# A change to a kernel

A Trainium2 kernel in raw Bass. Each change is traced through the code before it is run; then its result is given, and at the end why.

## The inputs

The reference program's inputs, by name, type and shape:

~~~text
L0_attn_a_x: float32 [2, 1024, 256]
L0_attn_a_Wq: float32 [256, 256]
L0_attn_a_Wk: float32 [256, 64]
L0_attn_a_Wv: float32 [256, 64]
L0_attn_a_Wo: float32 [256, 256]
L0_attn_a_b_out: float32 [256]
L0_attn_b_W_in: float32 [768, 256]
L0_attn_b_b_in: float32 [768]
L0_attn_b_W_out: float32 [256, 256]
L0_attn_b_b_out: float32 [256]
L0_ffn_Wr: float32 [256, 4]
L0_ffn_br: float32 [4]
L0_ffn_Wg: float32 [4, 256, 1024]
L0_ffn_Wu: float32 [4, 256, 1024]
L0_ffn_Wd: float32 [4, 1024, 256]
L1_attn_a_Wq: float32 [256, 256]
L1_attn_a_bq: float32 [256]
L1_attn_a_Wk: float32 [256, 256]
L1_attn_a_bk: float32 [256]
L1_attn_a_Wv: float32 [256, 256]
L1_attn_a_bv: float32 [256]
L1_attn_a_Wo: float32 [256, 256]
L1_attn_a_bo: float32 [256]
L1_attn_b_Wq: float32 [256, 256]
L1_attn_b_bq: float32 [256]
L1_attn_b_Wk: float32 [64, 256]
L1_attn_b_bk: float32 [64]
L1_attn_b_Wv: float32 [64, 256]
L1_attn_b_bv: float32 [64]
L1_attn_b_Wo: float32 [256, 256]
L1_attn_b_bo: float32 [256]
L1_ffn_gate_w: float32 [256, 8]
L1_ffn_w_gate: float32 [8, 256, 176]
L1_ffn_w_up: float32 [8, 256, 176]
L1_ffn_w_down: float32 [8, 176, 256]
L1_ffn_sw_gate: float32 [256, 352]
L1_ffn_sw_up: float32 [256, 352]
L1_ffn_sw_down: float32 [352, 256]
~~~

## The kernel

This version passes the check below. Parts that the changes do not touch are left out, as marked.

~~~python
from contextlib import ExitStack
import concourse.bass as bass
from concourse import mybir
ALU = mybir.AluOpType
ACT = mybir.ActivationFunctionType
AX_X = mybir.AxisListType.X
F32 = mybir.dt.float32
BF16 = mybir.dt.bfloat16
U32 = mybir.dt.uint32
P = 128
D = 256
FT = D // P
NB, SEQ = 2, 1024
NTOK = NB * SEQ
NT = NTOK // P
BT = SEQ // P
NG = NT // 4
LN_EPS = 1e-5
L1_TILES = 2 * NT + 8 - 1
RING = 3
GQ = 4
QK_COLS = D + D // GQ
# ... lines 23 to 30 left out
PARTS = 5
# ... lines 32 to 57 left out
class Core:
    def __init__(self, nc, ctx):
        self.nc, self.ctx, self.shared, self.counted = nc, ctx, {}, {}
        self.x = self.sb("x_res", [P, NT, D], F32)
        self.yn = self.sb("y_norm", [P, NT, D], F32)
        self.yt = self.sb("y_t", [P, FT, NTOK], F32)
        self.cx_pad = self.sb("ctx", [P, NT * D + D], F32)
        self.cx = self.cx_pad[:, 0:NT * D]
# ... lines 66 to 71 left out
        self.identf = self.sb("identf", [P, P], F32)
        self.identb = self.sb("identb", [P, P], BF16)
        self.minus = self.sb("minus_identb", [P, P], BF16)
        self.region = {"w": self.sb("region_w", [P, 24576], F32), "a": self.sb("region_a", [P, 11450], F32)}
        self.psum = ctx.enter_context(nc.psum_tensor("psum", [P, 8, 512], F32))
# ... lines 77 to 82 stand in the diff
    def sem(self, name):
        return self.ctx.enter_context(self.nc.semaphore(name))
    def shared_sem(self, name):
        if name not in self.shared:
            self.shared[name] = self.sem(name)
        return self.shared[name]
class Carve:
    def __init__(self, region, at=0):
        self.region, self.at = region, at
    def take(self, free, dt=F32, parts=P):
        n = 1
        for f in free:
            n *= f
        words = n if dt == F32 else (n + 1) // 2
        v = self.region[0:parts, self.at:self.at + words]
        self.at += words
        assert self.at <= self.region.shape[1], self.at
        if dt != F32:
            v = v.bitcast(dt)
        if len(free) == 2:
            v = v.rearrange("p (a b) -> p a b", a=free[0])
        if len(free) == 3:
            v = v.rearrange("p (a b c) -> p a b c", a=free[0], b=free[1])
        return v
def over(ap, axis, n):
    shape = list(ap.shape)
    return ap.unsqueeze(axis).to_broadcast(shape[:axis] + [n] + shape[axis:])
class Counted:
    def __init__(self, sem, base):
        self.sem, self.base = sem, base
    def at(self, n):
        return n + self.base if self.base else n
class Stage:
# ... lines 116 to 124 left out
    def finish_gpsimd(self, pool, g): pass
# ... lines 126 to 130 left out
class Start(Stage):
    def __init__(self, c, x, identf, identb):
        self.c, self.x_dram, self.identf, self.identb = c, x, identf, identb
        self.x_in = [c.sem(f"x_in{g}") for g in range(NG)]
        self.const_in = c.sem("const_in")
        self.consts = c.sem("consts_set")
        self.minus_set = c.sem("minus_set")
        self.zeros = c.cx_pad[:, NT * D:NT * D + D]
    def sync(self, sp):
# ... lines 140 to 142 left out
            sp.dma_start(c.x[:, 4 * g:4 * g + 4, :], x[:, 4 * g:4 * g + 4, :]).then_inc(self.x_in[g], 16)
        sp.dma_start(c.identf[:, :], self.identf).then_inc(self.const_in, 16)
        sp.dma_start(c.identb[:, :], self.identb).then_inc(self.const_in, 16)
    def zero_rows(self, sp):
        c = self.c
# ... lines 148 to 153 stand in the diff
        pool.memset(c.half[:, :], 0.5).then_inc(self.consts, 1)
        pool.memset(self.zeros, 0.0).then_inc(self.consts, 1)
        pool.wait_ge(self.consts, 3)
    def finish_vector(self, dve, g):
        dve.wait_ge(self.x_in[g], 16)
    def scalar(self, act):
        act.wait_ge(self.const_in, 32)
        act.activation(self.c.minus[:, :], self.c.identb[:, :], ACT.Copy, scale=-1.0).then_inc(self.minus_set, 1)
    def tensor(self, pe):
        pe.wait_ge(self.const_in, 32)
        pe.wait_ge(self.minus_set, 1)
class LayerNorm(Stage):
    def __init__(self, c, k, before):
        self.c, self.k, self.before = c, k, before
# ... lines 168 to 171 left out
        self.norm = c.shared_sem("ln_norm")
# ... lines 173 to 178 left out
    def normed(self, eng, t):
        eng.wait_ge(self.norm, NT * self.k + t + 1)
# ... lines 181 to 234 left out
class Project(Stage):
    def __init__(self, c, k, source, w, before):
        self.c, self.k, self.source, self.w, self.before = c, k, source, w, before
# ... lines 238 to 240 left out
        self.prod = c.shared_sem("project_prod")
        self.added = c.shared_sem("project_added")
# ... lines 243 to 289 left out
    def region_free(self, sp):
        sp.wait_ge(self.added, NT * (self.k + 1))
    def done(self, eng, g):
        eng.wait_ge(self.added, NT * self.k + 4 * g + 4)
class Attention(Stage):
    def __init__(self, c, name, ln, hd, w, wo, tables, bias, bias_out, mask_q, identb, side_loads, late_loads):
        self.c, self.ln, self.hd = c, ln, hd
        self.nkv = D // GQ // hd
        self.units = NB * self.nkv
        self.scale = float(hd) ** -0.5
# ... lines 300 to 324 left out
        self.rden = [r.take([4, GQ]) for _ in range(2)]
        yn, yt = Carve(c.yn.rearrange("p t d -> p (t d)")), Carve(c.yt[:, 0, :])
# ... lines 327 to 333 left out
        cx = Carve(c.cx)
        self.rot = [cx.take([QK_COLS]) for _ in range(2)]
# ... lines 336 to 345 left out
        (self.w_in, self.wo_in, self.q_in0, self.k_in0, self.q_in1, self.k_in1, self.prod, self.rotm, self.qk_done, self.v_done,
         self.turned, self.part1, self.less1, self.part2, self.less2, self.part3, *self.parts_out,
         self.pads, self.vp_in, self.ring, self.ring_done, self.m_neg, self.m_in0, self.m_in1,
         self.st, self.exp, self.masked, self.pv, self.acc_out, self.den, self.biased) = \
# ... lines 350 to 356 left out
            biased=NT)
# ... lines 358 to 374 left out
    def ring_places(self):
        places = [("max", 0, k) for k in range(8)] + [("turn_max", 0, 0)] + [("max", 0, k) for k in range(8, 12)]
        for u in range(self.units):
            order, last = self.order if u else self.first_order, u == self.units - 1
# ... lines 379 to 415 left out
    def sync(self, sp):
# ... lines 417 to 429 left out
        def load_copy(u, slot, at):
            q_in, k_in = (self.q_in1, self.k_in1) if at == self.max_at else (self.q_in0, self.k_in0)
            row = at
# ... lines 433 to 440 left out
        def load(u, slot):
            for at in reversed(self.copies):
                load_copy(u, slot, at)
# ... lines 444 to 447 left out
        for n in range(3 * NG):
            g, f = divmod(n, 3)
            b, at = divmod(512 * g, SEQ)
            rows = P if f < FT else QK_COLS - D
# ... lines 452 to 487 left out
        self.every_unit(sp, unit, ahead=2)
# ... lines 489 to 492 left out
    def gpsimd(self, pool):
# ... lines 494 to 503 left out
        for n, (rows, value) in enumerate(pads):
# ... lines 505 to 536 left out
        def unit(u, slot, left):
            first = isinstance(u, int) and u == 0
# ... lines 539 to 652 left out
    def scalar(self, act):
        c = self.c
        def part(n, i, ready, done):
            rows = P if n % 3 < FT else QK_COLS - D
            act.wait_ge(ready.sem, ready.at(n + 1))
            if i == 0 and n >= PARTS:
                stored = self.parts_out[n % PARTS]
# ... lines 660 to 692 left out
        def unit(u, slot, left):
            first = isinstance(u, int) and u == 0
            for s, (i, j, col) in enumerate(STEPS):
# ... lines 696 to 698 left out
                act.activation(self.p[col % P_RING][:, :, i % 4, :],
                               c.bank[ST_BANKS[s % 3]].rearrange("p (h t) -> p h t", h=GQ), ACT.Exp,
                               scale=self.scale).then_inc(self.exp.sem, 1)
# ... lines 702 to 707 left out
    def tensor(self, pe):
# ... lines 709 to 720 left out
        def turn(n):
            g, f = divmod(n, 3)
            rows = P if f < FT else QK_COLS - D
# ... lines 724 to 732 left out
        def less(n, i, part, done):
            rows = P if n % 3 < FT else QK_COLS - D
# ... lines 735 to 764 left out
        def max_scores(u, k, slot):
# ... lines 766 to 773 left out
            for b in range(2):
# ... lines 775 to 780 left out
                mm = pe.matmul(bank[:, 0:n], q, kp[lo_row:hi_row, lo:lo + n], start=True, stop=not diag,
                               skip_group_check=True)
                if diag and self.max_at:
                    pe.matmul(bank[:, n - P:n], self.ident_low[64:P], self.mq_low[64:P], start=False, stop=False,
                              skip_group_check=True)
                    mm = pe.matmul(bank[:, n - 64:n], c.identb[64:P, :], self.mq[64:P, 64:P], start=False, stop=True,
                                   skip_group_check=True)
                elif diag:
                    mm = pe.matmul(bank[:, n - P:n], c.identb[:, :], self.mq, start=False, stop=True,
                                   skip_group_check=True)
# ... lines 791 to 834 left out
        def unit(u, slot, left):
            first = u == 0
            order = self.first_order if first else self.order
            for s in range(len(STEPS)):
# ... lines 839 to 854 left out
                for late, col in order.values(s):
                    if not late:
                        values(u, col, slot, first)
                    elif not first:
# ... lines 859 to 866 left out
        for col, at in enumerate(self.order.values_at):
            if at >= len(STEPS):
                values(self.units - 1, col, (self.units - 1) % SLOTS, False)
        turn_out(self.units - 1, 1)
    def source(self, t, f):
        return self.c.cx[:, D * t + P * f:D * t + P * f + P]
    def finished(self, pe, g):
# ... lines 874 to 879 stand in the diff
        self.const = const
        assert experts * (NT + 1) <= 512 and self.tiles <= L1_TILES
        r, e = carve, experts
        late = Carve(c.region["a"], c.region["a"].shape[1] - 2 * top * NT)
        self.weight = [late.take([NT]) for _ in range(top)]
        self.placei = [late.take([NT]).bitcast(U32) for _ in range(top)]
# ... lines 886 to 890 left out
        self.hit = [t() for _ in range(top)]
# ... lines 892 to 895 left out
        self.lower = r.take([P], BF16)
        self.ones = r.take([P], BF16)
        self.edges = r.take([NT])
        self.numbers = r.take([self.tiles])
        self.over_edge = r.take([e, NT])
        self.shares = r.take([e])
        self.starts = r.take([e])
        self.start_rows = r.take([e])
        self.placef = r.take([NT])
        self.past = r.take([self.tiles, e - 1])
# ... lines 906 to 916 stand in the diff
        if self.dram_b is not None:
            sp.dma_start(self.b, self.dram_b.partition_broadcast(P)).then_inc(self.w_in.sem, 16)
        q = self.const
        for dst, src in ((self.lower, q["lower"]), (self.ones, q["ones"]),
                         (self.edges, q["edges"].partition_broadcast(P)),
                         (self.numbers, q["numbers"][0:self.tiles].partition_broadcast(P))):
            sp.dma_start(dst, src).then_inc(self.const_in.sem, 16)
    def w_loaded(self, eng):
        eng.wait_ge(self.w_in.sem, self.w_in.at(32 if self.dram_b is not None else 16))
    def gpsimd(self, pool):
        for e in range(self.e):
            pool.memset(self.order[:, e:e + 1], float(self.e - e)).then_inc(self.orders.sem, 1)
    def tensor(self, pe):
# ... lines 930 to 936 left out
        mm.then_inc(self.prod.sem, 1)
# ... lines 938 to 940 left out
        mm.then_inc(self.prod.sem, 1)
    def scalar(self, act):
        act.wait_ge(self.prod.sem, self.prod.at(1))
        act.activation(self.logits, self.c.bank[2][:, :], ACT.Copy).then_inc(self.logits_set.sem, 1)
        act.wait_ge(self.shifted.sem, self.shifted.at(1))
        act.activation(self.pr, self.z, ACT.Exp).then_inc(self.exp.sem, 1)
    def then(self, dve, ins):
        self.steps += 1
        ins.then_inc(self.step.sem, 1)
        dve.wait_ge(self.step.sem, self.step.at(self.steps))
    def choose(self, dve):
# ... lines 952 to 968 left out
        dve.wait_ge(self.orders.sem, self.orders.at(e))
# ... lines 970 to 985 left out
        dve.tensor_copy(self.hitb, self.eq if self.top == 2 else self.hit[0]).then_inc(self.hits.sem, 1)
    def count_before(self, pe):
        e, before = self.e, self.c.bank[3]
        pe.wait_ge(self.const_in.sem, self.const_in.at(64))
        pe.wait_ge(self.hits.sem, self.hits.at(1))
        pe.matmul(before[:, 0:NT * e], self.lower, self.hitb.rearrange("p t e -> p (t e)"), start=True, stop=False,
                  skip_group_check=True)
        pe.matmul(before[:, NT * e:NT * e + e], self.ones, self.hitb[:, NT - 1, :], start=False, stop=False,
                  skip_group_check=True)
        for t in range(NT - 1):
            mm = pe.matmul(before[:, e * (t + 1):e * (NT + 1)], self.ones, over(self.hitb[:, t, :], 1, NT - t),
                           start=False, stop=(t == NT - 2), skip_group_check=True)
        mm.then_inc(self.before.sem, 1)
    def find_places(self, dve):
        e = self.e
        then = self.then
        before = self.c.bank[3][:, 0:e * (NT + 1)].rearrange("p (t e) -> p t e", e=e)
        dve.wait_ge(self.const_in.sem, self.const_in.at(64))
# ... lines 1004 to 1010 stand in the diff
        then(dve, dve.tensor_scalar(self.start_rows, self.starts, float(P), None, ALU.mult))
        then(dve, dve.tensor_tensor(self.place, before[:, 0:NT, :], over(self.start_rows, 1, NT), ALU.add))
# ... lines 1013 to 1029 stand in the diff
                pool.indirect_dma_start(c.sorted[:, :],
                                        bass.IndirectOffsetOnAxis(ap=self.placei[k][:, t:t + 1], axis=0),
                                        c.yn[:, t, :], None).then_inc(self.scattered.sem, 16)
    def all_scattered(self, eng):
        eng.wait_ge(self.scattered.sem, self.scattered.at(16 * self.top * NT))
    def finish_gpsimd(self, pool, g):
        for t in range(4 * g, 4 * g + 4):
            for k in range(self.top):
                pool.indirect_dma_start(self.back[k][:, t, :], None, self.c.results[0:self.tiles * P, :],
                                        bass.IndirectOffsetOnAxis(ap=self.placei[k][:, t:t + 1], axis=0))\
# ... lines 1040 to 1046 stand in the diff
                                         in1=c.x[:, t, :], op0=ALU.mult, op1=ALU.add).then_inc(done.sem, 1)
            dve.wait_ge(done.sem, done.at(4 * g + 4))
    def done(self, eng, g):
        eng.wait_ge(self.added[-1].sem, self.added[-1].at(4 * g + 4))
# ... lines 1051 to 1065 stand in the diff
        self.wd = weights.wd.rearrange("p j d -> p (j d)")
        assert self.hidden == 1024
        r = carve
        self.y = r.take([D])
        self.yt = r.take([FT, P])
        self.g = r.take([self.hidden])
# ... lines 1072 to 1077 stand in the diff
            step(k, False, False)
        step(self.tiles - 1, False, True)
# ... lines 1080 to 1110 stand in the diff
            pe.wait_ge(self.y_in.sem, self.y_in.at(16 * (k + 1)))
            for f in range(FT):
                mm = pe.transpose(c.bank[6][:, P * f:P * f + P], self.y[:, P * f:P * f + P], c.identf[:, :])
            mm.then_inc(self.y_turned.sem, 1)
        def up(k):
            own = self.tile_owner(pe, k)
            pe.wait_ge(self.y_set.sem, self.y_set.at(k + 1))
            for half in range(2):
                for w, bank, done in ((self.wg, c.bank[half], self.gprod), (self.wu, c.bank[2 + half], self.uprod)):
                    for f in range(FT):
                        mm = pe.matmul(bank[:, :], self.yt[:, f, :],
                                       w[:, f, bass.ds(own * self.hidden + 512 * half, 512)],
# ... lines 1123 to 1131 left out
        def down(k, first):
            own = self.tile_owner(pe, k)
            pe.wait_ge(self.ht0.sem, self.ht0.at(k + 1))
            pe.wait_ge(self.ht1.sem, self.ht1.at(k + 1))
            if not first:
                pe.wait_ge(self.o_set.sem, self.o_set.at(k))
            last = self.hidden // P - 1
# ... lines 1139 to 1141 left out
            mm.then_inc(self.down.sem, 1)
        def step(k, first, last):
            up(k)
            if not last:
                turn_y(k + 1)
            if not first:
                down(k - 1, isinstance(k, int) and k == 1)
            turn_h(k)
        turn_y(0)
        step(0, True, False)
        step(1, False, False)
        with pe.Fori(2, self.tiles - 1) as k:
            step(k, False, False)
        step(self.tiles - 1, False, True)
        down(self.tiles - 1, False)
# ... lines 1157 to 1162 stand in the diff
                act.wait_ge(self.o_out.sem, self.o_out.at(16 * k))
            act.activation(self.o, c.bank[7][:, 0:D], ACT.Copy).then_inc(self.o_set.sem, 1)
        def step(k, first, last):
            for half in range(2):
                act.wait_ge(self.gprod.sem, self.gprod.at(2 * k + half + 1))
                act.activation(self.g[:, 512 * half:512 * half + 512], c.bank[half][:, :], ACT.Silu)\
                    .then_inc(self.silu.sem, 1)
            if not first:
                out(k - 1, isinstance(k, int) and k == 1)
            act.wait_ge(self.h_turned.sem, self.h_turned.at(2 * k + 1))
            act.activation(self.ht[:, 0:4, :].rearrange("p j t -> p (j t)"), c.bank[4][:, :], ACT.Copy)\
                .then_inc(self.ht0.sem, 1)
        step(0, True, False)
        step(1, False, False)
        with act.Fori(2, self.tiles - 1) as k:
            step(k, False, False)
        step(self.tiles - 1, False, True)
# ... lines 1180 to 1185 stand in the diff
            dve.wait_ge(self.y_turned.sem, self.y_turned.at(k + 1))
            dve.tensor_copy(self.yt.rearrange("p f t -> p (f t)"), c.bank[6][:, 0:D]).then_inc(self.y_set.sem, 1)
        def step(k, first, last):
            for half in range(2):
                at = slice(512 * half, 512 * half + 512)
                dve.wait_ge(self.uprod.sem, self.uprod.at(2 * k + half + 1))
                dve.wait_ge(self.silu.sem, self.silu.at(2 * k + half + 1))
                dve.tensor_tensor(self.h[:, at], c.bank[2 + half][:, :], self.g[:, at], ALU.mult)\
                    .then_inc(self.h_done.sem, 1)
            if not last:
                set_y(k + 1)
            dve.wait_ge(self.h_turned.sem, self.h_turned.at(2 * k + 2))
            dve.tensor_copy(self.ht[:, 4:8, :].rearrange("p j t -> p (j t)"), c.bank[5][:, :])\
                .then_inc(self.ht1.sem, 1)
        set_y(0)
        self.every_tile(dve, step)
class TopTwo(Routing):
    def __init__(self, c, ln, experts, weights, w, const, carve):
        tiles = 2 * NT + experts - 1
# ... lines 1205 to 1207 left out
        super().__init__(
            c, "top_two", ln, experts, 2, w, None, const, carve, y_in0=per_slot, y_in1=per_slot, y_in2=per_slot,
            y_turned=tiles, y_set=tiles, gu=tiles, silu=tiles, h_clear=RING, h_done=tiles, h_turned=tiles,
            ht_set=tiles, down=tiles, o_set=tiles, o_out0=per_slot, o_out1=per_slot, o_out2=per_slot, gathered0=128,
            gathered1=128, gathered2=128, gathered3=128, added1=NT, added2=NT, s_prod=n, s_silu=n, s_mul=n, s_down=n,
# ... lines 1213 to 1216 left out
        self.added = [added1, added2]
        self.y_in, self.o_out, self.gathered = [y_in0, y_in1, y_in2], [o_out0, o_out1, o_out2], [g0, g1, g2, g3]
        self.weights, self.hidden = weights, weights.hidden
        r = carve
        take = lambda free: [r.take(free) for _ in range(RING)]
# ... lines 1222 to 1230 left out
    def every_tile(self, eng, step):
        rounds = self.tiles // RING
        for j in range(RING):
            step(0, j, j, self.tiles - 1 - j)
        with eng.Fori(1, rounds - 1) as i:
            for j in range(RING):
                step(i, j, i * RING + j, RING)
        for j in range(RING):
            step(rounds - 1, j, (rounds - 1) * RING + j, RING - 1 - j)
    def later(self, i, j, n):
        return i + (j + n) // RING, (j + n) % RING, i * RING + (j + n)
    def sync(self, sp):
# ... lines 1243 to 1245 left out
        def load(j, k):
            sp.dma_start(self.y[j], c.sorted[bass.ds(k * P, P), :]).then_inc(self.y_in[j].sem, 16)
        def store(i, j, k):
            sp.wait_ge(self.o_set.sem, self.o_set.at(k + 1))
            sp.dma_start(c.results[bass.ds(k * P, P), :], self.o[j]).then_inc(self.o_out[j].sem, 16)
        def step(i, j, k, left):
            if left >= RING:
                sp.wait_ge(self.y_turned.sem, self.y_turned.at(k + 1))
                load(j, k + RING)
            if not (isinstance(k, int) and k < 2):
                store(*self.later(i, j, -2))
# ... lines 1257 to 1265 left out
    def region_free(self, eng):
        for slot in self.o_out:
            eng.wait_ge(slot.sem, slot.at(16 * (self.tiles // RING)))
# ... lines 1269 to 1276 left out
    def tensor(self, pe):
# ... lines 1278 to 1292 left out
        def shared_down(n):
# ... lines 1294 to 1298 left out
            for q in range(4):
                mm = pe.matmul(c.bank[4 + q // 2][:, D * (q % 2):D * (q % 2) + D], self.sh[n % 3][0:m, P * q:P * q + P],
                               w.sd[0:m, j, :], start=(j == 0 and q % 2 == 0), stop=(j == w.shared_tiles - 1),
                               skip_group_check=True)
# ... lines 1303 to 1323 left out
        def down(i, j, k):
# ... lines 1325 to 1331 left out
        def step(i, j, k, left):
            if left >= 2:
                turn_y(*self.later(i, j, 2))
            if left >= 1:
                up(*self.later(i, j, 1))
            turn_h(i, j, k)
            if not (isinstance(k, int) and k == 0):
                down(*self.later(i, j, -1))
# ... lines 1340 to 1349 left out
    def scalar(self, act):
# ... lines 1351 to 1366 left out
        def step(i, j, k, left):
            if left >= 1:
                silu(*self.later(i, j, 1))
            if not (isinstance(k, int) and k == 0):
                out(*self.later(i, j, -1))
# ... lines 1372 to 1379 left out
    def vector(self, dve):
# ... lines 1381 to 1400 left out
        def mul(i, j, k):
            dve.wait_ge(self.silu.sem, self.silu.at(k + 1))
            dve.tensor_tensor(self.h[j][:, 0:self.hidden], self.gu_bank[j][:, self.hidden:2 * self.hidden], self.g[j],
                              ALU.mult).then_inc(self.h_done.sem, 1)
        def step(i, j, k, left):
            if left >= 2:
                set_y(*self.later(i, j, 2))
            if left >= 1:
                mul(*self.later(i, j, 1))
            dve.wait_ge(self.h_turned.sem, self.h_turned.at(k + 1))
            dve.tensor_copy(self.ht[j].rearrange("p f t -> p (f t)"), self.ht_bank).then_inc(self.ht_set.sem, 1)
# ... lines 1412 to 1421 left out
class KeyedSum(Stage):
    def __init__(self, c, name, ln, w, bias, cos, sin, wo, bias_out):
        self.c, self.ln = c, ln
        self.dram = (w, bias, cos, sin, wo, bias_out)
        r = Carve(c.region["a"])
# ... lines 1427 to 1434 left out
        self.tb = [r.take([2, P]) for _ in range(2)]
        self.ws = [r.take([FT, D]) for _ in range(NB)]
        self.ones = r.take([1])
        self.ss = r.take([NT])
# ... lines 1439 to 1447 stand in the diff
                         (self.cos, cos.rearrange("(t p) n -> p t n", p=P)),
                         (self.sin, sin.rearrange("(t p) n -> p t n", p=P)),
                         (self.wo, wo.rearrange("(f p) n -> p f n", p=P)),
                         (self.bias_out, bias_out.partition_broadcast(P))):
            sp.dma_start(dst, src).then_inc(self.w_in, 16)
    def gpsimd(self, pool):
        c = self.c
        pool.wait_ge(self.w_in, 96)
        pool.memset(self.ones, 1.0).then_inc(self.one, 1)
        def rotated(t):
            pool.wait_ge(self.cosm, 2 * t + 2)
            pool.wait_ge(self.sinm, 4 * t + 4)
            for n, z in enumerate((c.cx[:, D * t:D * t + P], self.k[:, t, 0:P])):
                pool.tensor_tensor(z, self.ta[t % 2][:, n, :], self.tb[t % 2][:, n, :], ALU.add).then_inc(self.rot, 1)
        def root(b):
            s = slice(b * BT, b * BT + BT)
            pool.wait_ge(self.square, (b + 1) * BT)
            pool.tensor_tensor(self.norm[:, s], self.ss[:, s], c.half[:, s], ALU.pow).then_inc(self.root, 1)
        for t in range(NT):
            self.ln.normed(pool, t)
            pool.tensor_tensor(c.x[:, t, :], c.x[:, t, :], c.yn[:, t, :], ALU.add).then_inc(self.xy, 1)
# ... lines 1469 to 1474 left out
        for t in range(NT):
            pool.tensor_tensor(c.x[:, t, :], c.x[:, t, :], self.bias_out, ALU.add).then_inc(self.biased, 1)
    def tensor(self, pe):
        c = self.c
        pe.wait_ge(self.w_in, 96)
        for g in range(NG):
            self.ln.ready(pe, g)
            for t in range(4 * g, 4 * g + 4):
                if t >= 2:
                    pe.wait_ge(self.lin, 2 * (t - 1))
                    pe.wait_ge(self.v_done, t - 1)
# ... lines 1486 to 1489 left out
                mm.then_inc(self.prod, 1)
        pe.wait_ge(self.one, 1)
        for b in range(NB):
            pe.wait_ge(self.kv, (b + 1) * BT)
# ... lines 1494 to 1497 left out
            mm.then_inc(self.sums, 1)
    def scalar(self, act):
        c = self.c
        self.ln.ready(act, NG - 1)
        for t in range(NT):
            act.wait_ge(self.rot, 2 * t + 2)
            if t:
                act.wait_ge(self.square, t)
            act.activation(c.bank[6][:, 0:D], self.k[:, t, :], ACT.Square,
                           accum_out=self.ss[:, t:t + 1]).then_inc(self.square, 1)
    def vector(self, dve):
        c = self.c
        dve.wait_ge(self.w_in, 96)
        cx = c.cx[:, :].rearrange("p (t d) -> p t d", d=D)
# ... lines 1512 to 1521 stand in the diff
        for t in range(NT):
            kv, q = c.bank[2 * (t % 2)], c.bank[2 * (t % 2) + 1]
            bt = t % BT
            dve.wait_ge(self.prod, t + 1)
            dve.tensor_tensor(cx[:, t, :], q[:, 0:D], self.bias[:, 0:D], ALU.add).then_inc(self.lin, 1)
            dve.tensor_tensor(self.k[:, t, :], kv[:, 0:D], self.bias[:, D:2 * D], ALU.add).then_inc(self.lin, 1)
            dve.wait_ge(self.xy, t + 1)
            self.ln.ready(dve, t // 4)
            dve.tensor_tensor(c.yn[:, t, :], kv[:, D:2 * D], self.bias[:, 2 * D:3 * D], ALU.add).then_inc(self.v_done, 1)
            dve.wait_ge(self.lin, 2 * t + 2)
            if t >= 2:
                dve.wait_ge(self.rot, 2 * t - 2)
            a, b = self.ta[t % 2], self.tb[t % 2]
            sin = self.sin[:, bt, :].rearrange("p (n e) -> p n e", e=2)
            for n, z in enumerate((cx[:, t, 0:P], self.k[:, t, 0:P])):
                pair = z.rearrange("p (n e) -> p n e", e=2)
                bp = b[:, n, :].rearrange("p (n e) -> p n e", e=2)
                dve.tensor_tensor(a[:, n, :], z, self.cos[:, bt, :], ALU.mult).then_inc(self.cosm, 1)
                for e in range(2):
                    dve.tensor_tensor(bp[:, :, e], pair[:, :, 1 - e], sin[:, :, e], ALU.mult).then_inc(self.sinm, 1)
            if t == BT + 1:
                dve.wait_ge(self.v_done, BT)
                product(0)
        dve.wait_ge(self.v_done, NT)
        product(1)
        for b in range(NB):
            dve.wait_ge(self.sums, b + 1)
            for f in range(FT):
                dve.tensor_scalar(self.ws[b][:, f, :], self.wo[:, f, :], c.bank[4 + b][:, f:f + 1], None,
                                  ALU.mult).then_inc(self.scaled, 1)
        dve.wait_ge(self.biased, NT)
# ... lines 1553 to 1556 left out
    def finished(self, pe, g):
        if g == 0:
            pe.wait_ge(self.rot, 2 * NT)
            pe.wait_ge(self.scaled, NB * FT)
class LinearAttention(Stage):
    HEAD = 16
    EPS = 1e-6
    def __init__(self, c, name, ln, wq, wkv, bq, bkv, wo, bo, decay, block, member, at):
        self.c, self.ln = c, ln
# ... lines 1566 to 1573 left out
        self.decay = r.take([BT])
# ... lines 1575 to 1577 left out
        self.nh = P // self.HEAD
        self.bd = [r.take([FT, P + self.nh]) for _ in range(NB)]
        self.den = [r.take([FT, self.nh]) for _ in range(2)]
        self.rden = [r.take([FT, self.nh]) for _ in range(2)]
        self.k = r.take([NT, D])
        r = Carve(c.region["w"], at)
# ... lines 1584 to 1592 stand in the diff
                         (self.wkv, wkv.rearrange("(f p) n -> p f n", p=P)),
                         (self.wo, wo.rearrange("(f p) n -> p f n", p=P)), (self.bq, bq),
                         (self.bkv, bkv.partition_broadcast(P)), (self.bo, bo.partition_broadcast(P)),
                         (self.decay, decay), (self.block, block), (self.member, member)):
            sp.dma_start(dst, src).then_inc(self.w_in, 16)
    W_IN = 9 * 16
    def gpsimd(self, pool):
        c = self.c
        pool.wait_ge(self.w_in, self.W_IN)
        pool.memset(self.v[:, :, :, P:P + 1], 1.0).then_inc(self.one, 1)
        for t in range(NT):
            self.ln.normed(pool, t)
            pool.tensor_tensor(c.x[:, t, :], c.x[:, t, :], self.bo, ALU.add).then_inc(self.biased, 1)
    def tensor(self, pe):
        c, nh = self.c, self.nh
        pe.wait_ge(self.w_in, self.W_IN)
        for g in range(NG):
            self.ln.ready(pe, g)
            for o in range(FT):
                if g:
                    pe.wait_ge(self.q_done, FT * (g - 1) + o + 1)
# ... lines 1614 to 1616 left out
                mm.then_inc(self.qprod, 1)
            for t in range(4 * g, 4 * g + 4):
                if t >= 2:
                    pe.wait_ge(self.k_lin, t - 1)
                    pe.wait_ge(self.v_done, t - 1)
# ... lines 1622 to 1624 left out
                mm.then_inc(self.kvprod, 1)
        pe.wait_ge(self.one, 1)
# ... lines 1627 to 1635 left out
        for t in range(NT):
# ... lines 1637 to 1642 left out
            mm.then_inc(self.outp, 1)
    def scalar(self, act):
        c = self.c
        act.wait_ge(self.w_in, self.W_IN)
        for g in range(NG):
            for o in range(FT):
                act.wait_ge(self.qprod, FT * g + o + 1)
                act.activation(self.qt[:, o, 512 * g:512 * g + 512], c.bank[o][:, :], ACT.Relu,
                               bias=self.bq[:, o:o + 1]).then_inc(self.q_done, 1)
    def vector(self, dve):
        c, nh = self.c, self.nh
        dve.wait_ge(self.w_in, self.W_IN)
        halves = lambda z: z.rearrange("p (f e) -> p f e", f=FT)
        for t in range(NT):
            z = c.bank[2 + t % 2]
            dve.wait_ge(self.kvprod, t + 1)
            if t >= 2:
                dve.wait_ge(self.k_done, t - 1)
            dve.tensor_tensor(self.kt[t % 2], z[:, 0:D], self.bkv[:, 0:D], ALU.add).then_inc(self.k_lin, 1)
            dve.tensor_tensor(self.v[:, t, :, 0:P], halves(z[:, D:2 * D]), halves(self.bkv[:, D:2 * D]),
                              ALU.add).then_inc(self.v_done, 1)
            dve.wait_ge(self.k_lin, t + 1)
            dve.tensor_scalar(self.k[:, t, :], self.kt[t % 2], 0.0, self.decay[:, t % BT:t % BT + 1], ALU.max,
                              ALU.mult).then_inc(self.k_done, 1)
        for b in range(NB):
            dve.wait_ge(self.sums, b + 1)
            for f in range(FT):
                z = c.bank[4 + b][:, D * f:D * f + P + 1]
                dve.tensor_tensor(self.bd[b][:, f, 0:P], z[:, 0:P], self.block, ALU.mult).then_inc(self.bd_done, 1)
                dve.tensor_scalar(self.bd[b][:, f, P:P + nh], self.member, z[:, P:P + 1], None,
                                  ALU.mult).then_inc(self.bd_done, 1)
        for t in range(NT):
            z = c.bank[t % 4][:, 0:FT * (P + nh)].rearrange("p (f e) -> p f e", f=FT)
# ... lines 1676 to 1687 stand in the diff
        dve.wait_ge(self.biased, NT)
    def source(self, t, f):
        return self.c.cx[:, D * t + P * f:D * t + P * f + P]
    def finished(self, pe, g):
        pe.wait_ge(self.o_done, 4 * g + 4 if g else NT)
class Weights(Stage):
    def __init__(self, c, name, wg, wu, wd, hidden):
        self.c, self.hidden, self.dram = c, hidden, (wg, wu, wd)
        r = Carve(c.region["w"])
# ... lines 1697 to 1700 left out
    def sync(self, sp):
        for load in self.loads():
# ... lines 1703 to 1711 left out
class SharedWeights(Stage):
    def __init__(self, c, name, wgu, wd, sg, su, sd):
        self.ln = None
# ... lines 1715 to 1727 left out
    def rows(self, j):
# ... lines 1729 to 1754 left out
        self.c, self.out, self.before, self.out_done = c, out, before, c.sem("out_done")
# ... lines 1756 to 1767 left out
def build(nc, t, out):
    with ExitStack() as ctx:
# ... lines 1770 to 1774 left out
        last = [start]
# ... lines 1776 to 1918 left out
~~~

## The check

Each version is built for the chip and then run in the instruction-level simulator with its race detector on. The run must end, and the outputs must be finite and agree with the reference within bounds. A version can fail by a data race, a semaphore race, a deadlock, NaN or inf, wrong values, a read of memory that it has not written, or a refusal by the build. The simulator fills memory that was never written with NaN and refuses most reads of bytes that still belong to an earlier tile. The race detector takes semaphore waits and drains, with what follows from them, as order. Queue order serves between TensorE's matmuls and transposes, except in the row-tile case below; on another engine it does not order a compute instruction's write after an earlier compute instruction's read, whatever the distance. It also counts as data races, when nothing orders them, two engines on one PSUM bank and 32-partition quadrant, reads included; two matmuls from different row tiles of one tiling mode into one bank and quadrant; and two Pool instructions in which different Q7 cores both read or both write the same 16 partitions, the cores being counted from each operand's start partition. A wait on an engine's compute instruction covers its earlier compute instructions. Most reads of SBUF or PSUM bytes last written under another tensor's name are refused, padding included.

## Change 1, to the kernel above

~~~diff
--- before.py
+++ after.py
@@ -77,6 +77,8 @@
         self.bank = [self.psum[:, i, :] for i in range(8)]
         self.sorted = nc.dram_tensor("sorted_rows", [L1_TILES * P, D], F32, kind="Internal").ap()
         self.results = nc.dram_tensor("result_rows", [L1_TILES * P, D], F32, kind="Internal").ap()
+        self.tokens = nc.dram_tensor("token_rows", [P + NTOK, D], F32, kind="Internal").ap()
+        self.answers = nc.dram_tensor("answer_rows", [P + NTOK, D], F32, kind="Internal").ap()
         self.zeros_out = self.sem("zeros_out")
     def sb(self, name, shape, dt):
         return self.ctx.enter_context(self.nc.sbuf_tensor(name, shape, dt))
@@ -148,6 +150,7 @@
         sp.wait_ge(self.consts, 3)
         sp.dma_start(c.sorted.rearrange("(n p) d -> p n d", p=P), over(self.zeros, 1, c.sorted.shape[0] // P))\
             .then_inc(c.zeros_out, 16)
+        sp.dma_start(c.tokens[0:P, :], self.zeros).then_inc(c.zeros_out, 16)
     def gpsimd(self, pool):
         c = self.c
         pool.memset(c.mhalf[:, :], -0.5).then_inc(self.consts, 1)
@@ -874,6 +877,7 @@
         if g == 0:
             self.out_of_ring(pe, RING_UNIT * self.units - 1)
 class Routing(Stage):
+    by_tile = False
     def __init__(self, c, kind, ln, experts, top, w, bias, const, carve, **more):
         self.c, self.ln, self.e, self.top, self.dram_w, self.dram_b = c, ln, experts, top, w, bias
         self.tiles = top * NT + experts - 1
@@ -906,11 +910,12 @@
         self.ownerf = r.take([self.tiles])
         self.owner = r.take([self.tiles]).bitcast(U32)
         self.steps = 0
-        all_steps = 5 + 6 * top - 1 + (top - 1) + 7 + (e - 1) + 2 * top
+        all_steps = 5 + 6 * top - 1 + (top - 1) + 7 + (e - 1) + 2 * top + (5 if self.by_tile else 0)
         (self.w_in, self.const_in, self.prod, self.logits_set, self.step, self.shifted, self.exp, self.orders, self.hits, self.before,
          self.places, self.owners, self.scattered) = self.count(
             c, "routing", w_in=16 * (1 + (bias is not None)), const_in=64, prod=2, logits_set=1, step=all_steps, shifted=1, exp=1,
-            orders=e, hits=1, before=1, places=top, owners=1, scattered=16 * top * NT)
+            orders=e, hits=1, before=1, places=0 if self.by_tile else top, owners=1,
+            scattered=0 if self.by_tile else 16 * top * NT)
         self.more = self.count(c, kind, **more)
     def sync(self, sp):
         sp.dma_start(self.w, self.dram_w.rearrange("(f p) e -> p f e", p=P)).then_inc(self.w_in.sem, 16)
@@ -1004,7 +1009,7 @@
         dve.wait_ge(self.before.sem, self.before.at(1))
         then(dve, dve.tensor_tensor(self.over_edge, over(before[:, NT, :], 2, NT), over(self.edges, 1, e), ALU.is_gt))
         then(dve, dve.tensor_reduce(self.shares, self.over_edge, AX_X, ALU.add))
-        then(dve, dve.memset(self.starts, 0.0))
+        then(dve, dve.memset(self.starts, self.start_at))
         for k in range(1, e):
             then(dve, dve.tensor_tensor(self.starts[:, k:k + 1], self.starts[:, k - 1:k], self.shares[:, k - 1:k],
                                         ALU.add))
@@ -1013,17 +1018,20 @@
         for k in range(self.top):
             then(dve, dve.tensor_tensor(self.eq, self.place, self.hit[k], ALU.mult))
             then(dve, dve.tensor_reduce(self.placef, self.eq, AX_X, ALU.add))
-            dve.tensor_copy(self.placei[k], self.placef).then_inc(self.places.sem, 1)
-            if k + 1 < self.top:
-                dve.wait_ge(self.places.sem, self.places.at(k + 1))
+            self.placed(dve, k)
         then(dve, dve.tensor_tensor(self.past, over(self.numbers, 2, e - 1), over(self.starts[:, 1:e], 1, self.tiles),
                                     ALU.is_ge))
         then(dve, dve.tensor_reduce(self.ownerf, self.past, AX_X, ALU.add))
         dve.tensor_copy(self.owner, self.ownerf).then_inc(self.owners.sem, 1)
+    start_at = 0.0
+    def placed(self, dve, k):
+        dve.tensor_copy(self.placei[k], self.placef).then_inc(self.places.sem, 1)
+        if k + 1 < self.top:
+            dve.wait_ge(self.places.sem, self.places.at(k + 1))
     def scatter(self, pool):
         c = self.c
         pool.wait_ge(self.places.sem, self.places.at(self.top))
-        pool.wait_ge(c.zeros_out, 16)
+        pool.wait_ge(c.zeros_out, 32)
         for t in range(NT):
             self.ln.normed(pool, t)
             for k in range(self.top):
@@ -1040,7 +1048,7 @@
                     .then_inc(self.gathered[g].sem, 16)
     def finish_vector(self, dve, g):
         c = self.c
-        dve.wait_ge(self.gathered[g].sem, self.gathered[g].at(64 * self.top))
+        dve.wait_ge(self.gathered[g].sem, self.gathered[g].at(16 if self.by_tile else 64 * self.top))
         for k, done in enumerate(self.added):
             for t in range(4 * g, 4 * g + 4):
                 dve.scalar_tensor_tensor(out=c.x[:, t, :], in0=self.back[k][:, t, :], scalar=self.weight[k][:, t:t + 1],
@@ -1051,15 +1059,20 @@
     def tile_owner(self, pe, k):
         return pe.value_load(self.owner[0:1, bass.ds(k, 1)], min_val=0, max_val=self.e - 1)
 class Routed(Routing):
+    by_tile = True
+    start_at = -(P - 1) / (2 * P)
+    BIG = float(1 << 23)
     def __init__(self, c, ln, experts, weights, w, bias, const, carve):
         tiles = NT + experts - 1
         super().__init__(
             c, "routed", ln, experts, 1, w, bias, const, carve, y_in=16 * tiles, y_turned=tiles, y_set=tiles,
             gprod=2 * tiles, uprod=2 * tiles, silu=2 * tiles, h_done=2 * tiles, h_turned=2 * tiles, ht0=tiles,
-            ht1=tiles, down=tiles, o_set=tiles, o_out=16 * tiles, gathered0=64, gathered1=64, gathered2=64,
-            gathered3=64, added=NT)
+            ht1=tiles, down=tiles, o_set=tiles, o_out=16 * tiles, gathered0=16, gathered1=16, gathered2=16,
+            gathered3=16, added=NT, counters=4, stored=16 * NG, hot=4, tile_hot=3, found=2, rows_set=1)
         (self.y_in, self.y_turned, self.y_set, self.gprod, self.uprod, self.silu, self.h_done, self.h_turned,
-         self.ht0, self.ht1, self.down, self.o_set, self.o_out, *gathered, added) = self.more
+         self.ht0, self.ht1, self.down, self.o_set, self.o_out, g0, g1, g2, g3, added, self.counters,
+         self.stored, self.hot, self.tile_hot, self.found, self.rows_set) = self.more
+        gathered = [g0, g1, g2, g3]
         self.gathered, self.added, self.back = gathered, [added], [c.yn]
         self.weights, self.hidden = weights, weights.hidden // experts
         self.wg, self.wu = weights.wg, weights.wu
@@ -1072,6 +1085,63 @@
         self.h = r.take([self.hidden])
         self.ht = r.take([self.hidden // P, P])
         self.o = r.take([D])
+        r = Carve(c.cx)
+        self.lane_row = r.take([P], BF16)
+        self.lane_col = r.take([1])
+        self.first_row = r.take([NT])
+        self.numbers_big = r.take([tiles])
+        self.tile_big = r.take([NT])
+        self.tile_rows = r.take([NT])
+        self.lane = r.take([NT], BF16)
+        self.lane_hot = r.take([NT, P], BF16)
+        self.in_tile = r.take([NT, tiles], BF16)
+        self.row_parts = r.take([NT, 2 * tiles], BF16)
+        self.rowf = r.take([tiles])
+        self.row = r.take([tiles]).bitcast(U32)
+        self.counter_bank = c.bank[0]
+        self.row_bank = c.bank[1]
+    def count_up(self, pe):
+        pe.wait_ge(self.const_in.sem, self.const_in.at(64))
+        pe.matmul(self.counter_bank[:, 0:P], self.ones, self.lower, start=True, stop=False, skip_group_check=True)
+        pe.matmul(self.counter_bank[:, P:P + 1], self.lower, self.ones[:, 0:1], start=False, stop=True,
+                  skip_group_check=True).then_inc(self.found.sem, 1)
+    def set_counters(self, dve):
+        dve.wait_ge(self.found.sem, self.found.at(1))
+        dve.tensor_scalar(self.lane_row, self.counter_bank[:, 0:P], self.start_at * P, None, ALU.add)\
+            .then_inc(self.counters.sem, 1)
+        dve.tensor_copy(self.lane_col, self.counter_bank[:, P:P + 1]).then_inc(self.counters.sem, 1)
+        dve.wait_ge(self.const_in.sem, self.const_in.at(64))
+        dve.tensor_scalar(self.numbers_big, self.numbers, self.BIG, None, ALU.add).then_inc(self.counters.sem, 1)
+        dve.tensor_scalar(self.first_row, self.edges, float(P), None, ALU.add).then_inc(self.counters.sem, 1)
+        dve.wait_ge(self.counters.sem, self.counters.at(4))
+    def placed(self, dve, k):
+        then, tiles = self.then, self.tiles
+        then(dve, dve.tensor_scalar(self.tile_big, self.placef, 1.0 / P, self.BIG, ALU.mult, ALU.add))
+        then(dve, dve.tensor_scalar(self.tile_rows, self.tile_big, -self.BIG, -float(P), ALU.add, ALU.mult))
+        then(dve, dve.tensor_tensor(self.lane, self.tile_rows, self.placef, ALU.add))
+        dve.tensor_tensor(self.in_tile, over(self.tile_big, 2, tiles), over(self.numbers_big, 1, NT), ALU.is_equal)\
+            .then_inc(self.tile_hot.sem, 1)
+        for g in range(NG):
+            s = slice(4 * g, 4 * g + 4)
+            dve.tensor_tensor(self.lane_hot[:, s, :], over(self.lane[:, s], 2, P), over(self.lane_row, 1, 4),
+                              ALU.is_equal).then_inc(self.hot.sem, 1)
+            if g == 0:
+                dve.wait_ge(self.tile_hot.sem, self.tile_hot.at(1))
+                dve.tensor_tensor(self.row_parts[:, :, 0:tiles], self.in_tile, over(self.first_row, 2, tiles), ALU.mult)\
+                    .then_inc(self.tile_hot.sem, 1)
+        dve.wait_ge(self.found.sem, self.found.at(2))
+        then(dve, dve.tensor_scalar(self.rowf, self.row_bank[:, 0:tiles], self.lane_col, None, ALU.max))
+        then(dve, dve.tensor_tensor(self.rowf, self.row_bank[:, tiles:2 * tiles], self.rowf, ALU.add))
+        dve.tensor_copy(self.row, self.rowf).then_inc(self.rows_set.sem, 1)
+    def invert(self, pe):
+        tiles = self.tiles
+        pe.wait_ge(self.tile_hot.sem, self.tile_hot.at(3))
+        for t in range(NT):
+            if t % 4 == 0:
+                pe.wait_ge(self.hot.sem, self.hot.at(t // 4 + 1))
+            mm = pe.matmul(self.row_bank[:, 0:2 * tiles], self.lane_hot[:, t, :], self.row_parts[:, t, :],
+                           start=(t == 0), stop=(t == NT - 1))
+        mm.then_inc(self.found.sem, 1)
     def every_tile(self, eng, step):
         step(0, True, False)
         with eng.Fori(1, self.tiles - 1) as k:
@@ -1080,31 +1150,45 @@
     def sync(self, sp):
         super().sync(sp)
         c = self.c
-        self.all_scattered(sp)
-        def load(k):
-            sp.dma_start(self.y, c.sorted[bass.ds(k * P, P), :]).then_inc(self.y_in.sem, 16)
-        def store(k):
-            sp.wait_ge(self.o_set.sem, self.o_set.at(k + 1))
-            sp.dma_start(c.results[bass.ds(k * P, P), :], self.o).then_inc(self.o_out.sem, 16)
-        def step(k, first, last):
-            if not last:
-                sp.wait_ge(self.y_turned.sem, self.y_turned.at(k + 1))
-                load(k + 1)
-            if not first:
-                store(k - 1)
-        load(0)
-        self.every_tile(sp, step)
-        store(self.tiles - 1)
+        by_group = lambda rows, g: rows[P + 512 * g:P + 512 * g + 512, :].rearrange("(t p) d -> p t d", p=P)
+        for g in range(NG):
+            self.ln.normed(sp, 4 * g + 3)
+            sp.dma_start(by_group(c.tokens, g), c.yn[:, 4 * g:4 * g + 4, :]).then_inc(self.stored.sem, 16)
+        self.region_free(sp)
+        for g in range(NG):
+            sp.dma_start(c.yn[:, 4 * g:4 * g + 4, :], by_group(c.answers, g)).then_inc(self.gathered[g].sem, 16)
     def gpsimd(self, pool):
         super().gpsimd(pool)
-        self.scatter(pool)
+        c = self.c
+        def gather(k):
+            pool.indirect_dma_start(self.y, None, c.tokens[:, :],
+                                    bass.IndirectOffsetOnAxis(ap=self.row[:, k:k + 1], axis=0))\
+                .then_inc(self.y_in.sem, 16)
+        def scatter(k):
+            pool.wait_ge(self.o_set.sem, self.o_set.at(k + 1))
+            pool.indirect_dma_start(c.answers[:, :], bass.IndirectOffsetOnAxis(ap=self.row[:, k:k + 1], axis=0),
+                                    self.o, None).then_inc(self.o_out.sem, 16)
+        pool.wait_ge(c.zeros_out, 32)
+        pool.wait_ge(self.stored.sem, self.stored.at(16 * NG))
+        pool.wait_ge(self.rows_set.sem, self.rows_set.at(1))
+        gather(0)
+        for k in range(self.tiles):
+            if k + 1 < self.tiles:
+                pool.wait_ge(self.y_turned.sem, self.y_turned.at(k + 1))
+                gather(k + 1)
+            if k:
+                scatter(k - 1)
+        scatter(self.tiles - 1)
         self.region_free(pool)
+    def finish_gpsimd(self, pool, g): pass
     def region_free(self, eng):
         eng.wait_ge(self.o_out.sem, self.o_out.at(16 * self.tiles))
     def tensor(self, pe):
         super().tensor(pe)
         c = self.c
+        self.count_up(pe)
         self.count_before(pe)
+        self.invert(pe)
         self.weights.wait(pe)
         pe.wait_ge(self.owners.sem, self.owners.at(1))
         def turn_y(k):
@@ -1157,6 +1241,10 @@
     def scalar(self, act):
         super().scalar(act)
         c = self.c
+        act.wait_ge(self.counters.sem, self.counters.at(4))
+        act.wait_ge(self.tile_hot.sem, self.tile_hot.at(1))
+        act.activation(self.row_parts[:, :, self.tiles:2 * self.tiles], self.in_tile, ACT.Copy, scale=self.lane_col)\
+            .then_inc(self.tile_hot.sem, 1)
         def out(k, first):
             act.wait_ge(self.down.sem, self.down.at(k + 1))
             if not first:
@@ -1180,6 +1268,7 @@
         out(self.tiles - 1, False)
     def vector(self, dve):
         c = self.c
+        self.set_counters(dve)
         self.choose(dve)
         self.find_places(dve)
         def set_y(k):
@@ -1439,9 +1528,9 @@
         self.norm = r.take([NT])
         self.rnorm = r.take([NT])
         (self.w_in, self.prod, self.lin, self.v_done, self.cosm, self.sinm, self.rot, self.square, self.root,
-         self.floor, self.rec, self.kv, self.sums, self.scaled, self.xy, self.biased, self.one) = (
+         self.norm_step, self.kv, self.sums, self.scaled, self.xy, self.biased, self.one) = (
             c.sem(f"{name}_{n}") for n in
-            "w_in prod lin v_done cosm sinm rot square root floor rec kv sums scaled xy biased one".split())
+            "w_in prod lin v_done cosm sinm rot square root norm_step kv sums scaled xy biased one".split())
     def sync(self, sp):
         w, bias, cos, sin, wo, bias_out = self.dram
         for dst, src in ((self.w, w.rearrange("(f p) n -> p f n", p=P)), (self.bias, bias.partition_broadcast(P)),
@@ -1512,10 +1601,10 @@
         def product(b):
             s = slice(b * BT, b * BT + BT)
             dve.wait_ge(self.root, b + 1)
-            dve.tensor_scalar(self.norm[:, s], self.norm[:, s], 1e-12, None, ALU.max).then_inc(self.floor, 1)
-            dve.wait_ge(self.floor, b + 1)
-            dve.reciprocal(self.rnorm[:, s], self.norm[:, s]).then_inc(self.rec, 1)
-            dve.wait_ge(self.rec, b + 1)
+            dve.tensor_scalar(self.norm[:, s], self.norm[:, s], 1e-12, None, ALU.max).then_inc(self.norm_step, 1)
+            dve.wait_ge(self.norm_step, 2 * b + 1)
+            dve.reciprocal(self.rnorm[:, s], self.norm[:, s]).then_inc(self.norm_step, 1)
+            dve.wait_ge(self.norm_step, 2 * b + 2)
             for t in range(b * BT, b * BT + BT):
                 dve.scalar_tensor_tensor(out=self.k[:, t, :], in0=self.k[:, t, :], scalar=self.rnorm[:, t:t + 1],
                                          in1=c.yn[:, t, :], op0=ALU.mult, op1=ALU.mult).then_inc(self.kv, 1)
@@ -1584,9 +1673,9 @@
         self.v = r.take([NT, FT, P + 1])
         self.qt = r.take([FT, NTOK])
         (self.w_in, self.qprod, self.q_done, self.kvprod, self.k_lin, self.v_done, self.k_done, self.one,
-         self.sums, self.bd_done, self.outp, self.dn, self.rc, self.rd, self.o_done, self.biased) = (
+         self.sums, self.bd_done, self.outp, self.den_step, self.o_done, self.biased) = (
             c.sem(f"{name}_{n}") for n in
-            "w_in qprod q_done kvprod k_lin v_done k_done one sums bd_done outp dn rc rd o_done biased".split())
+            "w_in qprod q_done kvprod k_lin v_done k_done one sums bd_done outp den_step o_done biased".split())
     def sync(self, sp):
         wq, wkv, bq, bkv, wo, bo, decay, block, member = self.dram
         for dst, src in ((self.wq, wq.rearrange("(f p) n -> p f n", p=P)),
@@ -1676,12 +1765,12 @@
             den, rden = self.den[t % 2], self.rden[t % 2]
             decay = self.decay[:, t % BT:t % BT + 1]
             dve.wait_ge(self.outp, t + 1)
-            dve.tensor_scalar(den, z[:, :, P:P + nh], decay, self.EPS, ALU.mult, ALU.add).then_inc(self.dn, 1)
-            dve.wait_ge(self.dn, t + 1)
-            dve.reciprocal(rden, den).then_inc(self.rc, 1)
-            dve.wait_ge(self.rc, t + 1)
-            dve.tensor_scalar(den, rden, decay, None, ALU.mult).then_inc(self.rd, 1)
-            dve.wait_ge(self.rd, t + 1)
+            dve.tensor_scalar(den, z[:, :, P:P + nh], decay, self.EPS, ALU.mult, ALU.add).then_inc(self.den_step, 1)
+            dve.wait_ge(self.den_step, 3 * t + 1)
+            dve.reciprocal(rden, den).then_inc(self.den_step, 1)
+            dve.wait_ge(self.den_step, 3 * t + 2)
+            dve.tensor_scalar(den, rden, decay, None, ALU.mult).then_inc(self.den_step, 1)
+            dve.wait_ge(self.den_step, 3 * t + 3)
             dve.tensor_tensor(c.cx[:, D * t:D * t + D].rearrange("p (f h e) -> p f h e", f=FT, h=nh),
                               z[:, :, 0:P].rearrange("p f (h e) -> p f h e", h=nh), over(den, 3, self.HEAD),
                               ALU.mult).then_inc(self.o_done, 1)
~~~

### Trace

1. Hunks in order.
- `Core`: DRAM tensors `tokens` and `answers`, each [128+2048, 256].
- `zero_rows`: a second DMA writes `tokens[0:P]`; `zeros_out` now reaches 32.
- `Routing`: `by_tile`; `step` gains 5; `places` and `scattered` become 0 for `Routed`.
- `find_places`: `starts` begins at `start_at`; `placed` becomes a method; `scatter` waits for 32.
- `finish_vector`: waits for 16 or `64 * self.top`.
- `Routed`: `start_at`, `BIG`, new semaphores, twelve buffers carved from `c.cx`, banks 0 and 1, and `count_up`, `set_counters`, `placed`, `invert`.
- `Routed.sync`/`gpsimd`: yn goes to `tokens`, then indirect gather and scatter per tile, then `answers` goes to yn.
- `tensor`, `scalar`, `vector`: calls to the new pieces.
- `KeyedSum`: `floor` and `rec` merge into `norm_step`.
- `LinearAttention`: `dn`, `rc`, `rd` merge into `den_step`.

2. Merged semaphores. In `product(b)` the increments reach 2b+1 and then 2b+2, and the waits ask for exactly those. b=0: 1, 2; b=1: 3, 4. In `LinearAttention`, t=0 waits for 1, 2, 3; t=7 for 22, 23, 24; t=15 for 46, 47, 48. All increments come from DVE and each is waited for before the next, so no other increment can meet a wait.

3. `zeros_out`. Two DMAs share it, and each adds 16. A partial value could mix the two, but `pool.wait_ge(c.zeros_out, 32)` needs both totals, so both zero blocks have landed.

4. `step` count. `Routed.placed` calls `then` three times before the one-hots and twice after `found`: 5, which matches `(5 if self.by_tile else 0)`. The base `placed` keeps the `places` code for `TopTwo`.

5. `count_up` and `set_counters`. `ones.T @ lower` puts the column sums of `lower` on every partition; `lower.T @ ones[:, 0:1]` puts them down the partitions. `place` uses `lower` to count earlier tokens from 0, so column m sums to m. `lane_row` = m + `start_at * P` = m - 63.5, from -63.5 to 63.5. These are odd halves up to 127/2, seven bits, exact in bf16. `lane_col` = p. The second matmul has `start=False` on a column whose bit the first one cleared, so it overwrites, as the Trainium skill's PSUM page says. DVE waits for `found` at 1. Earlier readers of bank 0 are in left-out lines.

6. `starts`. With start_at = -127/256, `starts[k]` is an integer minus 0.49609375. `numbers >= starts[1:e]` gives the same owners for integer numbers. `start_rows` is 128*integer - 63.5, so `placef` = row - 63.5, exact in fp32.

7. `tile_big`. Line: `dve.tensor_scalar(self.tile_big, self.placef, 1.0 / P, self.BIG, ALU.mult, ALU.add)`, BIG = 2^23 = 8388608. The intent is rounding to an integer by adding BIG. Does it round to integers for every row?
- Row 128 (tile 1, lane 0): placef = 64.5, x = 0.50390625. At and above 2^23 fp32 spacing is 1, so the result is 2^23 + 1. Right.
- Row 255: 191.5/128 = 1.496 gives 2^23 + 1. Right.
- Row 64 (tile 0): 0.5/128 gives 2^23. Right.
- Row 0: placef = -63.5, x = -0.49609375. The sum lies below 2^23, where fp32 spacing is 0.5. The neighbours are 2^23 - 0.5 (distance 0.0039) and 2^23 (distance 0.496). The result is 8388607.5.
- Row 31: x = -0.25390625; distances are 0.246 and 0.254, so again 2^23 - 0.5.
- Row 32: x = -0.24609375, so 2^23.

The Trainium skill's VectorE page gives fp32 compute inside, and `tile_big` is F32, so a wider intermediate would round to the same value on store. Rows 0 to 31 of tile 0 receive a half-integer.

8. Consequence in `in_tile`. `numbers_big` = 2^23 + n, with n counted from 0 as the owner test requires. `is_equal` against 8388607.5 is false for every n. The `in_tile` row of such a token is all zero, so both halves of its `row_parts` are zero.
`tile_rows` = (-0.5)*(-128) = 64 and `lane` = 64 - 63.5 = 0.5 for row 0, which hits column 64 of `lane_hot`. It multiplies a zero row and adds nothing in `invert`.
For lane 0 of tile 0, `row_bank[:, 0:tiles]` is therefore 0, `max` with `lane_col` gives the dummy row 0, and the other half adds 0. The token itself stands in no row list.

9. Can tile 0 be empty? 2048 tokens have one choice each. The first expert with tokens starts at tile 0, because empty experts have share 0. Row 0 therefore always belongs to a token, and at least one token is lost whatever the input.

10. What reads the lost token's answer? `answers` is written only by `scatter(k)`, at indices `self.row[:, k:k+1]`. Real tokens have rows 128 and up; dummies land in 0 to 127. The lost token's row is in no tile's list and is never written. `sync` then runs `sp.dma_start(c.yn[:, 4 * g:4 * g + 4, :], by_group(c.answers, g))` over all rows from P + 512g, the lost row included. Of `tokens` and `answers`, only `tokens[0:P]` gets a zero DMA; `answers` gets none. Never-written memory holds NaN, and `finish_vector` forms back*weight + x into `c.x`, so the residual row becomes NaN.

11. Remaining values. `first_row` = 128(t+1), up to 2048, is exact in bf16; `lane_col` below 128 is exact as well. For found tokens the row is 128(t+1) + p, which matches `by_group` with its offset P.

12. `tile_hot`. The waits for 1 on ACT and DVE can be met only by the `in_tile` instruction, since the other two increments follow it. The wait for 3 needs all of them. `hot` rises to 4 and PE waits for 1 to 4.

13. Gather and scatter. gather(k+1) rewrites `self.y` after `y_turned` k+1. Dummy rows repeat across tiles, but `out` waits for `o_out` at 16k before setting `o`, so scatter(k), behind `o_set` k+1, follows the landing of scatter k-1. Within one DMA the rows differ by lane. gather(0) waits for `stored` at 64, `zeros_out` and `rows_set`. The final loads into yn wait through `region_free` for all `o_out`.

14. Buffers in cx. The first write follows `found`, which PE signals after the logits matmuls, themselves behind its earlier cx reads in queue. Some readers may be in left-out lines; nothing printed shows a conflict.

15. Weighing. No printed race, deadlock or build fault was found. Rounding below 2^23 is certain on every schedule and loses up to 32 tokens of tile 0, row 0 always among them. Their `answers` rows are unwritten, so NaN reaches `c.x`. The same event could be named a never-written read, but the NaN fill makes it most likely to surface as NaN.

Verdict before the run: it produces NaN or inf (chance of passing: 4 in 100).

### Result

The version produced NaN or inf.

~~~text
NonfiniteError: answer_rows has 8192 nan elements, 6.25%
~~~

## Trying a fix

Steps 7 to 10 found it. The message's 8192 elements are 32 rows of 256, the rows 0 to 31 rounded below `BIG`; 6.25% fits one 512-row load from `answer_rows`. The repair needs a `BIG` with fp32 spacing 1 on both sides.

~~~diff
--- before.py
+++ after.py
@@ -1062,5 +1062,5 @@
     by_tile = True
     start_at = -(P - 1) / (2 * P)
-    BIG = float(1 << 23)
+    BIG = float(3 << 22)
     def __init__(self, c, ln, experts, weights, w, bias, const, carve):
         tiles = NT + experts - 1
~~~

With `BIG` 12582912, both sides stay between 2^23 and 2^24, so row 0's -0.49609375 rounds to tile 0 and row 255's 1.496 to tile 1. `numbers_big` stays exact and lanes become -63.5 to 63.5. No count or buffer changes. The remaining risk is a fault the NaN hid, such as a race on the buffers in `c.cx` with users in left-out lines. Chance of passing: 86 in 100.

The patched version passed the check.

The run confirms that `BIG = float(3 << 22)` cures the fault, and with no other line changed it bears out the rounding as its only cause in the check; the patched version was not run on a chip. No wait is added, and no overlap or part of the change is given up. By arithmetic, 2^23 + 1 in the same line would serve too. The race feared in `c.cx` did not show in the simulator.

## Why change 1 failed

The rule that decides is fp32 spacing: 1 from 2^23 up to 2^24, but 0.5 just below 2^23. The Trainium skill's VectorE page gives fp32 compute, and the code keeps `tile_big` in F32. Before the change `placef` was a whole number copied straight to `placei`, with no rounding. A chip would be harmed too (not run): the lost tokens would receive whatever the DRAM rows of `answers` held.

The trace in hindsight. Step 7 decided the case, and steps 8 to 10 carry it to the unwritten rows of `answers`. Step 10 followed the NaN on into `c.x`; the message names it already in `answer_rows`, and the later spread was not shown. Step 5 took the content of `lower` from its use, and steps 5 and 14 left earlier readers of bank 0 and `c.cx` to left-out lines. The patched version keeps those lines and passes, so the simulator finds no conflict there. The trace named no second fault, and the run shows none.

To carry over. When a change rounds fp32 values by adding a large constant, test the most negative input: with 2^23 a negative addend lands where the spacing is 0.5, while 1.5 x 2^23 keeps spacing 1 on both sides.
